# A change to a kernel

A Trainium2 kernel in Tile for eight cores. Each change is traced through the code before it is run; then its result is given, and at the end why.

## The inputs

From the reference program:

~~~python
kernel_name = 'mk_vit_tower_d1_tok_img2048_r4_a6f3b7'
~~~

The reference program's inputs, by name, type and shape, before any split over the cores:

~~~text
x: bfloat16 [16, 192, 64, 2]
L0_tok_log_dt: bfloat16 [192]
L0_tok_B_ri: bfloat16 [192, 64, 2]
L0_tok_inv_A_real: bfloat16 [192, 64]
L0_tok_A_imag: bfloat16 [192, 64]
L0_attn_weight_qkv: bfloat16 [3072, 512]
L0_attn_weight_proj: bfloat16 [512, 2048]
L0_ffn_router_weight: bfloat16 [64, 512]
L0_ffn_router_bias: bfloat16 [64]
L0_ffn_expert_bias: bfloat16 [64, 512]
~~~

## The kernel

This version passes the check below.

~~~python
import math
from contextlib import ExitStack
import ml_dtypes
import numpy as np
from concourse import mybir
from concourse.libnrt import PhysicalAddress
from concourse.replica_groups import get_dma_mask_from_physical, logical_to_physical_core_id
from concourse.kernels.custom_comms.mesh import tile_mesh_alltoall_device, tile_mesh_allgather_device
F32 = mybir.dt.float32
I32 = mybir.dt.int32
I16 = mybir.dt.int16
BF16 = mybir.dt.bfloat16
ACT = mybir.ActivationFunctionType
ALU = mybir.AluOpType
AX = mybir.AxisListType
NCORE = 8
B, H, N, L = 16, 192, 64, 512
HL = H // NCORE
CB = B // NCORE
TOK = CB * H
NA = L // 128
NH, NKV, D = 16, 4, 128
E_ = 64
GROUPS = [list(range(8))]
TWO_PI = 2.0 * math.pi
SIN_SCALE = TWO_PI * (1.0 - 1e-6) / 65536.0
NEG = -1.0e30
EPS = 1e-5
def input_shard_spec():
    ax = ("core_a", "core_b", "hbm")
    return {
        "x": (None, ax, None, None),
        "L0_tok_log_dt": (ax,),
        "L0_tok_B_ri": (ax, None, None),
        "L0_tok_inv_A_real": (ax, None),
        "L0_tok_A_imag": (ax, None),
        "L0_attn_weight_qkv": (ax, None),
        "L0_attn_weight_proj": (None, ax),
    }
NW = HL * 128
NG = 2 * HL * NA
B1, B0 = 8, 16
HM = 16
NM = HM * (B1 + B0)
ND = (HL - HM) * 128
KF, KR = 100, 56
MAGIC = 12582912.0
MAGIC_TURN = MAGIC * 65536.0
def _route(arm):
    rank = arm.logical % NCORE
    phys = [logical_to_physical_core_id(arm.logical - rank + r, arm.node_id_4) for r in range(NCORE)]
    masks = [get_dma_mask_from_physical(p, phys[0]) for p in phys]
    return rank, PhysicalAddress.from_phys(phys[0], node_id=arm.node_id_4), masks
def _tables():
    bf = ml_dtypes.bfloat16
    df = np.zeros((KF, NW + NG), np.float32)
    dr = np.zeros((KR, NM + NG + ND), np.float32)
    for h in range(HL):
        for piece in range(3):
            row = 32 * piece + h
            df[row, NG + h * 128 : NG + (h + 1) * 128] = np.arange(128) - 64
            for g in range(2):
                o = g * HL * NA + h * NA
                df[row, o : o + NA] = 128.0 * np.arange(NA) + 64
        for piece in range(2):
            row = 32 * piece + h
            if h < HM:
                dr[row, h * B1 : (h + 1) * B1] = B0 * np.arange(B1)
                o = HM * B1 + h * B0
                dr[row, o : o + B0] = np.arange(B0)
            else:
                o = NM + NG + (h - HM) * 128
                dr[row, o : o + 128] = np.arange(128)
            for g in range(2):
                o = g * HL * NA + h * NA
                dr[row, NM + o : NM + o + NA] = 128.0 * np.arange(NA)
    df[96, NG:] = 1.0
    df[97, : HL * NA] = 1.0
    df[98, HL * NA : NG] = 1.0
    df[99, NG:] = 1.0
    off = np.zeros((128, 128), np.float32)
    q = 16384.0
    off[96, 0::2] = q
    off[97, 0::2], off[97, 1::2] = q, -q
    off[98, :] = 2 * q
    off[99] = MAGIC
    swap = np.zeros((128, 128), np.float32)
    swap[np.arange(128), np.arange(128) ^ 1] = 1.0
    ident = np.eye(128, dtype=np.float32)
    i = np.arange(128)
    mask0 = np.where(i[None, :] <= i[:, None], 0.0, NEG)
    mask1 = np.where(np.arange(64)[None, :] <= (i % 64)[:, None], 0.0, NEG)
    consts = np.concatenate([ident, off, swap, mask0, mask1], axis=1)
    return df.astype(bf), dr.astype(bf), consts.astype(bf)
def kernel(tc, ins, outs):
    nc = tc.nc
    out = outs[0]
    df_np, dr_np, consts_np = _tables()
    df_d = nc.inline_tensor(df_np)
    dr_d = nc.inline_tensor(dr_np)
    consts_d = nc.inline_tensor(consts_np)
    x, log_dt, B_ri = ins["x"], ins["L0_tok_log_dt"], ins["L0_tok_B_ri"]
    invA, A_im = ins["L0_tok_inv_A_real"], ins["L0_tok_A_imag"]
    wqkv, wproj = ins["L0_attn_weight_qkv"], ins["L0_attn_weight_proj"]
    wr, rb, eb = ins["L0_ffn_router_weight"], ins["L0_ffn_router_bias"], ins["L0_ffn_expert_bias"]
    V, G, A, T = nc.vector, nc.gpsimd, nc.scalar, nc.tensor
    with ExitStack() as st:
        const = st.enter_context(tc.tile_pool(name="const", bufs=1))
        big = st.enter_context(tc.tile_pool(name="big", bufs=1))
        psum = st.enter_context(tc.psum_pool(name="psum", bufs=1))
        ssm_cm = tc.tile_pool(name="ssm", bufs=1)
        ssm = ssm_cm.__enter__()
        def ps(shape, dt, tag, name):
            return psum.tile(shape, dt, tag=tag, bufs={"q": 2, "s": 4, "t": 1, "o": 1}[tag], name=name)
        aim_b = ssm.tile([HL, N], BF16, name="aim_b")
        inv_b = ssm.tile([HL, N], BF16, name="inv_b")
        ldt_b = ssm.tile([HL, 1], BF16, name="ldt_b")
        bri = ssm.tile([HL, N, 2], BF16, name="bri")
        cst = const.tile([128, 576], BF16, name="cst")
        df = ssm.tile([KF, NW + NG], BF16, name="df")
        dr = ssm.tile([KR, NM + NG + ND], BF16, name="dr")
        xin = ssm.tile([128, 3, N * 2], BF16, name="xin")
        wq_nat = ssm.tile([128, 3, 512], BF16, name="wq_nat")
        wp_nat = const.tile([128, 4, 256], BF16, name="wp_nat")
        wr_nat = const.tile([E_, 512], BF16, name="wr_nat")
        rb_t = const.tile([1, E_], BF16, name="rb_t")
        eb_t = const.tile([E_, 512], BF16, name="eb_t")
        nc.sync.dma_start(out=inv_b[:], in_=invA[:, :])
        A.dma_start(out=ldt_b[:], in_=log_dt[:].unsqueeze(1))
        nc.sync.dma_start(out=aim_b[:], in_=A_im[:, :])
        A.dma_start(out=cst[:, 0:256], in_=consts_d[:, 0:256])
        nc.sync.dma_start(out=wr_nat[:], in_=wr[:, :])
        nc.sync.dma_start(out=wq_nat[:], in_=wqkv[:, :].rearrange("(j p) f -> p j f", p=128))
        nc.sync.dma_start(out=dr[:], in_=dr_d[:, :])
        A.dma_start(out=bri[:], in_=B_ri[:, :, :])
        nc.sync.dma_start(out=df[:, 0:1216], in_=df_d[:, 0:1216])
        nc.sync.dma_start(
            out=xin[:],
            in_=x[:, :, :, :].rearrange("c h n r -> (c h) (n r)").rearrange("(j p) f -> p j f", p=128),
        )
        nc.sync.dma_start(out=df[:, 1216:], in_=df_d[:, 1216:])
        nc.sync.dma_start(out=cst[:, 256:], in_=consts_d[:, 256:])
        nc.sync.dma_start(out=wp_nat[:], in_=wproj[:, :].rearrange("(m p) e -> p m e", p=128))
        nc.sync.dma_start(out=rb_t[:], in_=rb[:].unsqueeze(0))
        nc.sync.dma_start(out=eb_t[:], in_=eb[:, :])
        ident = cst[:, 0:128]
        swap = cst[:, 256:384]
        mask0 = cst[:, 384:512]
        mask1 = cst[:, 512:576]
        epst = const.tile([128, 1], F32, name="epst")
        G.memset(epst[:], EPS)
        lr = ssm.tile([KR, 128], BF16, name="lr")
        G.memset(lr[:], 0.0)
        onesd = const.tile([128, 128], BF16, name="onesd")
        G.memset(onesd[:], 1.0 / L)
        ones = const.tile([1, 128], BF16, name="ones")
        G.memset(ones[:], 1.0)
        order = tc.manual_schedule(
            engines={mybir.EngineType.PE, mybir.EngineType.DVE, mybir.EngineType.Activation, mybir.EngineType.Pool}
        )
        order.__enter__()
        warm = ssm.tile([1, 1], F32, name="warm")
        A.activation(warm[:], epst[0:1], ACT.Exp)
        P2 = [HL, N, 2]
        def flat(t):
            return t.rearrange("h n r -> h (n r)")
        def two(ap):
            return ap.unsqueeze(2).broadcast_to(P2)
        dt = ssm.tile([HL, 1], F32, name="dt")
        A.activation(dt[:], ldt_b[:], ACT.Exp)
        eA = ssm.tile(P2, F32, name="eA")
        A.activation(eA[:], two(inv_b[:]), ACT.Exp)
        wrm = const.tile([E_, 1], F32, name="wrm")
        wrc = const.tile([E_, 512], BF16, name="wrc")
        A.activation(wrc[:], wr_nat[:], ACT.Copy, scale=-1.0 / L, accum_out=wrm[:])
        A.activation(wrc[:], wr_nat[:], ACT.Identity, bias=wrm[:])
        wsq = ssm.tile([128, 3], F32, name="wsq")
        wq_c = ssm.tile([128, 3, 512], BF16, name="wq_c")
        A.activation(wq_c[:, 0], wq_nat[:, 0], ACT.Copy, scale=1.0 / L, accum_out=wsq[:, 0:1])
        par = ssm.tile([HL, 5, N, 2], BF16, name="par")
        V.tensor_copy(par[:, 0], ldt_b[:].unsqueeze(2).broadcast_to(P2))
        V.tensor_copy(par[:, 1], two(inv_b[:]))
        V.tensor_copy(par[:, 2, :, 0], aim_b[:])
        V.tensor_scalar(par[:, 2, :, 1], aim_b[:], -1.0, None, op0=ALU.mult)
        lf = ssm.tile([128, 128], BF16, name="lf")
        V.tensor_copy(lf[:], cst[:, 128:256])
        f, fr, re = (ssm.tile(P2, F32, name=n) for n in ("f", "fr", "re"))
        V.tensor_scalar(re[:], eA[:], dt[:], -1.0, op0=ALU.mult, op1=ALU.mult)
        V.tensor_scalar(f[:], two(aim_b[:]), dt[:], 65536.0 / TWO_PI, op0=ALU.mult, op1=ALU.mult)
        rrem = ssm.tile(P2, F32, name="rrem")
        G.tensor_copy(lr[0:HL], flat(re[:]))
        G.tensor_tensor(flat(rrem[:]), flat(re[:]), lr[0:HL], op=ALU.subtract)
        G.tensor_copy(lr[32 : 32 + HL], flat(rrem[:]))
        G.tensor_copy(par[:, 3], two(bri[:, :, 0]))
        G.tensor_copy(par[:, 4, :, 0], bri[:, :, 1])
        G.tensor_scalar(par[:, 4, :, 1], bri[:, :, 1], -1.0, 1.0, op0=ALU.mult, op1=ALU.mult)
        V.tensor_scalar(fr[:], f[:], MAGIC_TURN, MAGIC_TURN, op0=ALU.add, op1=ALU.subtract)
        V.tensor_tensor(fr[:], f[:], fr[:], op=ALU.subtract)
        rem = fr
        for piece in range(3):
            view = lf[32 * piece : 32 * piece + HL, :]
            V.tensor_copy(view, flat(rem[:]))
            if piece < 2:
                nxt = ssm.tile(P2, F32, name=f"rem{piece}")
                V.tensor_tensor(flat(nxt[:]), flat(rem[:]), view, op=ALU.subtract)
                rem = nxt
        prT = ps([128, 5, HL], BF16, "o", "prT")
        for j in range(5):
            T.transpose(prT[:, j], flat(par[:, j]), ident[:HL, :HL])
        wrT = const.tile([128, NA, E_], BF16, name="wrT")
        tp = ps([128, NA, E_], BF16, "t", "tp3")
        for a in range(NA):
            T.transpose(tp[:, a, :], wrc[:, a * 128 : (a + 1) * 128], ident[:E_, :E_])
        def small(name, k=1, dtp=F32):
            return ssm.tile([128, k, HL] if k > 1 else [128, HL], dtp, name=name)
        dtT, eAT, pT = small("dtT"), small("eAT"), small("pT", 3)
        A.activation(dtT[:], prT[:, 0], ACT.Exp)
        A.activation(eAT[:], prT[:, 1], ACT.Exp)
        V.tensor_copy(pT[:], prT[:, 2:5])
        aimT, bT = pT[:, 0], pT[:, 1:3]
        yi = small("yi", 2, I32)
        reT = small("reT")
        V.tensor_tensor(reT[:], eAT[:], dtT[:], op=ALU.mult)
        V.scalar_tensor_tensor(yi[:, 0], aimT, 65536.0 / TWO_PI, dtT[:], op0=ALU.mult, op1=ALU.mult)
        V.scalar_tensor_tensor(yi[:, 1], aimT, 32768.0 / TWO_PI, dtT[:], op0=ALU.mult, op1=ALU.mult)
        th = small("th")
        A.activation(th[:], reT[:], ACT.Tanh, scale=-0.5)
        den, a2 = small("den"), small("a2")
        G.tensor_tensor(den[:], eAT[:], eAT[:], op=ALU.mult)
        G.tensor_tensor(a2[:], aimT, aimT, op=ALU.mult)
        G.tensor_tensor(den[:], den[:], a2[:], op=ALU.add)
        V.tensor_copy(wrT[:], tp[:])
        mm = ssm.tile([128, NM], F32, name="mm")
        gmag = ssm.tile([128, NG], F32, name="gmag")
        mag = ssm.tile([128, HL, B1, B0], BF16, name="mag")
        magf = mag[:].rearrange("p h b c -> p (h b c)")
        for o, n, dst in (
            (0, NM, mm[:]),
            (NM, NG, gmag[:]),
            (NM + NG, 512, magf[:, HM * 128 : HM * 128 + 512]),
            (NM + NG + 512, 512, magf[:, HM * 128 + 512 :]),
        ):
            pr = ps([128, 512], F32, "q", "pr")
            T.matmul(pr[:, :n], lr[:], dr[:, o : o + n], start=True, stop=True)
            A.activation(dst, pr[:, :n], ACT.Exp)
        m1 = mm[:, 0 : HM * B1].rearrange("p (h b) -> p h b", h=HM)
        m0 = mm[:, HM * B1 :].rearrange("p (h b) -> p h b", h=HM)
        for i in range(4):
            hs = slice(4 * i, 4 * i + 4)
            G.tensor_tensor(
                mag[:, hs],
                m1[:, hs].unsqueeze(3).broadcast_to([128, 4, B1, B0]),
                m0[:, hs].unsqueeze(2).broadcast_to([128, 4, B1, B0]),
                op=ALU.mult,
            )
        def low16(ap):
            return ap.bitcast(I16)[..., ::2]
        sn = ssm.tile([128, NW], BF16, name="sn")
        wst = ssm.tile([128, NW], BF16, name="wst")
        def phase(o, n):
            pf = ps([128, 512], F32, "s", "pf")
            T.matmul(pf[:, :n], lf[0:KF, :], df[:, o : o + n], start=True, stop=True)
            return pf
        pfs = {}
        def sine(i):
            pf = pfs.pop(i)
            A.activation(sn[:, i * 512 : (i + 1) * 512], low16(pf[:]), ACT.Sin, scale=SIN_SCALE)
        def weight(eng, i):
            s = slice(i * 512, (i + 1) * 512)
            eng.tensor_tensor(wst[:, s], magf[:, s], sn[:, s], op=ALU.mult)
        V.tensor_reduce(wsq[:, 1:3], wq_nat[:, 1:3], axis=AX.X, op=ALU.add)
        V.tensor_scalar(wsq[:, 1:3], wsq[:, 1:3], 1.0 / L, None, op0=ALU.mult)
        for j in range(3):
            V.tensor_scalar(wq_c[:, j], wq_nat[:, j], wsq[:, j : j + 1], None, op0=ALU.subtract)
        pfg = phase(0, NG)
        ti = ssm.tile([128, NG], I32, name="ti")
        V.tensor_copy(ti[:], pfg[:, :NG])
        A.preload_act_table(ACT.Sin)
        syh = small("syh", 2)
        A.activation(
            syh[:].rearrange("p k h -> p (k h)"),
            low16(yi[:].rearrange("p k h -> p (k h)")),
            ACT.Sin,
            scale=SIN_SCALE,
        )
        gsin = ssm.tile([128, NG], F32, name="gsin")
        A.activation(gsin[:], low16(ti[:]), ACT.Sin, scale=SIN_SCALE)
        pfs[0] = phase(NG, 512)
        sine(0)
        wq_mine = ssm.tile([128, NA, 384], BF16, name="wq_mine")
        for half in range(2):
            tp = ps([128, 2, 512], BF16, "to"[half], "tp")
            for k in range(2):
                for j in range(3):
                    a = half * 2 + k
                    T.transpose(tp[:, k, j * 128 : (j + 1) * 128], wq_c[:, j, a * 128 : (a + 1) * 128], ident)
            (A.copy if half else V.tensor_copy)(wq_mine[:, half * 2 : half * 2 + 2], tp[:, :, 0:384])
        wqT = big.tile([128, NCORE, NA, 384], BF16, name="wqT")
        rx = big.tile([128, NCORE, CB, NA, HL], BF16, name="rx")
        rr = big.tile([128, CB, NCORE, HL], BF16, name="rr")
        wpT = big.tile([128, NCORE, 2, 576], BF16, name="wpT")
        xch = tc.collective(replica_groups=GROUPS, shared_outs=[wqT[:], rx[:], rr[:], wpT[:]], sems=4)
        cc = xch.__enter__()
        def send(i, dst, src, **pattern):
            return i, cc.remote_dma_broadcast_einops(dst, src, remote_sem=cc.sems[i], **pattern)
        def receive(i, inc, dst):
            cc.wait_inc(cc.sems[i], inc, acquire=[dst])
        got_wq = send(
            0, wqT[:].rearrange("p r a e -> p r (a e)"), wq_mine[:].rearrange("p a e -> p (a e)"), repeat="R p f -> S p R f"
        )
        for i in (1, 2):
            pfs[i] = phase(NG + i * 512, 512)
        cT = [ssm.tile([128, B, HL], BF16, name=f"cs{r}") for r in range(2)]
        ct = ps([128, 3, 128], BF16, "o", "ct")
        for j in range(3):
            T.transpose(ct[:, j, :], xin[:, j], ident)
        pfs[3] = phase(NG + 3 * 512, 512)
        sine(1)
        A.copy(cT[0][:].rearrange("p c h -> p (c h)"), ct[:].rearrange("p j q -> p (j q)"))
        weight(G, 0)
        weight(G, 1)
        ct1 = ps([128, B, HL], F32, "t", "ct1")
        T.matmul(ct1[:], swap, cT[0][:], start=True, stop=True)
        for i in (4, 5):
            pfs[i] = phase(NG + i * 512, 512)
        sine(2)
        sine(3)
        A.copy(cT[1][:], ct1[:])
        sine(4)
        sine(5)
        A.preload_act_table_set("natural_log_exp_and_others")
        p, s2, t0 = small("p"), small("s2"), small("t0")
        sy, sh = syh[:, 0], syh[:, 1]
        V.tensor_scalar(p[:], th[:], 1.0, None, op0=ALU.add)
        V.scalar_tensor_tensor(den[:], th[:], 1.0, den[:], op0=ALU.subtract, op1=ALU.mult)
        V.reciprocal(den[:], den[:])
        def b2(ap):
            return ap.unsqueeze(1).broadcast_to([128, 2, HL])
        e1 = small("e1", 2)
        ma, mb, pp, bb, qq = small("ma", 2), small("mb", 2), small("pp", 2), small("bb", 2), small("qq", 2)
        V.scalar_tensor_tensor(bb[:], bT, 2.0, b2(den[:]), op0=ALU.mult, op1=ALU.mult)
        V.scalar_tensor_tensor(s2[:], sh, 2.0, sh, op0=ALU.mult, op1=ALU.mult)
        V.tensor_tensor(e1[:, 1], p[:], sy, op=ALU.mult)
        V.tensor_tensor(t0[:], s2[:], p[:], op=ALU.mult)
        gs = ssm.tile([128, 2, HL, NA], F32, name="gs")
        V.tensor_tensor(gs[:].rearrange("p g h a -> p (g h a)"), gmag[:], gsin[:], op=ALU.mult)
        V.scalar_tensor_tensor(e1[:, 0], th[:], 2.0, t0[:], op0=ALU.mult, op1=ALU.subtract)
        V.tensor_tensor(ma[:], e1[:], b2(eAT[:]), op=ALU.mult)
        V.tensor_tensor(mb[:], e1[:], b2(aimT), op=ALU.mult)
        V.tensor_tensor(pp[:, 0], ma[:, 0], mb[:, 1], op=ALU.subtract)
        V.tensor_tensor(pp[:, 1], mb[:, 0], ma[:, 1], op=ALU.add)
        V.tensor_tensor(ma[:], pp[:], b2(bb[:, 0]), op=ALU.mult)
        V.tensor_tensor(mb[:], pp[:], b2(bb[:, 1]), op=ALU.mult)
        V.tensor_tensor(qq[:, 0], ma[:, 0], mb[:, 1], op=ALU.subtract)
        V.tensor_tensor(qq[:, 1], mb[:, 0], ma[:, 1], op=ALU.add)
        xr = ssm.tile([128, 2, HL, NA], F32, name="xr")
        xi = ssm.tile([128, 2, HL, NA], F32, name="xi")
        g12 = ssm.tile([128, 2, HL, NA], F32, name="g12")
        for dst, k in ((xr, 0), (xi, 1)):
            V.tensor_tensor(
                dst[:],
                gs[:],
                qq[:, k].unsqueeze(1).unsqueeze(3).broadcast_to([128, 2, HL, NA]),
                op=ALU.mult,
            )
        V.tensor_tensor(g12[:, 0], xr[:, 0], xi[:, 1], op=ALU.add)
        V.tensor_tensor(g12[:, 1], xr[:, 1], xi[:, 0], op=ALU.subtract)
        u = ssm.tile([128, 2, HL, NA, B], BF16, name="u")
        def outer(eng, hg, r):
            hs = slice(hg * 8, hg * 8 + 8)
            cv = cT[r][:, :, hs].rearrange("p c h -> p h c").unsqueeze(2).broadcast_to([128, 8, NA, B])
            gv = g12[:, r, hs].unsqueeze(3).broadcast_to([128, 8, NA, B])
            eng.tensor_tensor(u[:, r, hs], cv, gv, op=ALU.mult)
        snd_h = big.tile([128, B, NA, HL], BF16, name="snd_h")
        snd_r = big.tile([128, B, HL], BF16, name="snd_r")
        sq = ssm.tile([128, 3, B, NA, 8], BF16, name="sq")
        def ssm_heads(hg):
            kp = ps([128, 8, NA, B], F32, "s", "kp")
            for h8 in range(8):
                h = hg * 8 + h8
                for r in range(2):
                    T.matmul(
                        kp[:, h8].rearrange("p a c -> p (a c)"),
                        wst[:, h * 128 : (h + 1) * 128],
                        u[:, r, h].rearrange("p a c -> p (a c)"),
                        start=r == 0,
                        stop=r == 1,
                    )
            hv = snd_h[:, :, :, hg * 8 : hg * 8 + 8]
            A.copy(hv.rearrange("p c a h -> p a c h"), kp[:].rearrange("p h a c -> p a c h"))
            return hv
        def norm_sums(hg, src, k, stt, o):
            for a in range(NA):
                T.matmul(
                    stt[:, k, :, o : o + 8], onesd[:], src[:, :, a],
                    start=a == 0, stop=a == NA - 1, skip_group_check=True,
                )
        def norm_scale(stt, hs):
            n = hs.stop - hs.start
            m2, var = (ssm.tile([128, B, n], F32, name=f"{k}{n}") for k in ("m2", "var"))
            A.activation(m2[:], stt[:, 0], ACT.Square)
            V.tensor_tensor(var[:], stt[:, 1], m2[:], op=ALU.subtract)
            A.activation(var[:], var[:], ACT.Ln, bias=epst[:])
            A.activation(snd_r[:, :, hs], var[:], ACT.Exp, scale=-0.5)
        outer(V, 0, 0)
        outer(G, 0, 1)
        outer(G, 2, 0)
        weight(G, 5)
        weight(V, 2)
        outer(V, 1, 0)
        outer(V, 1, 1)
        weight(V, 3)
        h0 = ssm_heads(0)
        weight(V, 4)
        outer(V, 2, 1)
        h1 = ssm_heads(1)
        sttA = ps([128, 2, B, 16], F32, "q", "sttA")
        sttB = ps([128, 2, B, 8], F32, "o", "sttB")
        norm_sums(0, h0, 0, sttA, 0)
        h2 = ssm_heads(2)
        for hg, hv in enumerate((h0, h1, h2)):
            V.tensor_tensor(sq[:, hg], hv, hv, op=ALU.mult)
        norm_sums(0, sq[:, 0], 1, sttA, 0)
        norm_sums(1, h1, 0, sttA, 8)
        norm_sums(1, sq[:, 1], 1, sttA, 8)
        norm_sums(2, h2, 0, sttB, 0)
        norm_sums(2, sq[:, 2], 1, sttB, 0)
        got_x = send(
            1, rx[:].rearrange("p s c a h -> p s (c a h)"), snd_h[:].rearrange("p (s c) a h -> p s (c a h)", c=CB),
            rearrange="R P S F -> S P R F",
        )
        pb, p1s = [[], []], []
        for i in range(2):
            for c in range(CB):
                t = const.tile([128, 4, 64], BF16, name=f"pb{c}{i}")
                G.memset(t[:], 0.0)
                pb[c].append(t)
        for g in range(NKV):
            t = const.tile([128, 2, CB, 192], BF16, name=f"p1_{g}")
            G.memset(t[:, :, 1, 0:64], 0.0)
            p1s.append(t)
        receive(*got_wq, wqT[:])
        norm_scale(sttA, slice(0, 16))
        norm_scale(sttB, slice(16, 24))
        got_r = send(2, rr[:], snd_r[:], rearrange="R p (S c) h -> S p c R h")
        receive(*got_x, rx[:])
        receive(*got_r, rr[:])
        wp_mine = big.tile([128, 2, 576], BF16, name="wp_mine")
        tp = ps([128, 2, 512], BF16, "t", "tp2")
        for k in range(2):
            for m in range(4):
                T.transpose(tp[:, k, m * 128 : (m + 1) * 128], wp_nat[:, m, k * 128 : (k + 1) * 128], ident)
        V.tensor_copy(wp_mine[:, :, 0:512], tp[:])
        rp = ps([128, 2, E_], F32, "s", "rp")
        for k in range(2):
            for m in range(4):
                T.matmul(rp[:, k], wp_nat[:, m, k * 128 : (k + 1) * 128], wrT[:, m], start=m == 0, stop=m == 3)
        A.copy(wp_mine[:, :, 512:576], rp[:])
        rbp = ps([128, E_], F32, "s", "rbp")
        T.matmul(rbp[:], ones[:], rb_t[:], start=True, stop=True)
        rbb = const.tile([128, E_], F32, name="rbb")
        A.copy(rbb[:], rbp[:])
        ssm_cm.__exit__(None, None, None)
        sb = st.enter_context(tc.tile_pool(name="sb", bufs=2, reuse_waits="tile"))
        xT = big.tile([128, NA, TOK], BF16, name="xT")
        rk = rr[:].rearrange("p c r h -> p c (r h)")
        rlo, rhi = rk[:, :, 0:128], rk[:, :, 128:192]
        rq = const.tile([128, 3], F32, name="rq")
        rhc = const.tile([1, CB, 64], BF16, name="rhc")
        def by_token(dst, src):
            for o, n, c, r, h in ((0, 192, 0, 0, 0), (256, 120, 1, 0, 0), (376, 8, 1, 5, 0), (192, 16, 1, 5, 8), (208, 48, 1, 6, 0)):
                if n < HL:
                    G.tensor_copy(dst[:, :, o : o + n], src[:, r, c, :, h : h + n])
                else:
                    G.tensor_copy(
                        dst[:, :, o : o + n].rearrange("p a (r h) -> p a r h", h=HL),
                        src[:, r : r + n // HL, c].rearrange("p r a h -> p a r h"),
                    )
        scale = 1.0 / math.sqrt(D)
        oT = big.tile([128, NH, TOK], BF16, name="oT")
        vs = []
        def project_v():
            for t in range(3):
                vp = ps([128, NKV, D], F32, "q", "vp")
                for a in range(NA):
                    T.matmul(vp[:], xT[:, a, t * 128 : (t + 1) * 128], wqT[:, 1::2, a, 256:384], start=a == 0, stop=a == NA - 1)
                vt = const.tile([128, NKV, D], BF16, name=f"v{t}")
                A.mul(vt[:], vp[:], rq[:, t : t + 1])
                vs.append(vt)
        qkv = []
        for g in range(NKV):
            q0 = const.tile([128, 4, CB, 128], BF16, name=f"q0_{g}")
            q1 = const.tile([128, CB, 4, 64], BF16, name=f"q1_{g}")
            kt = const.tile([128, TOK], BF16, name=f"kt_{g}")
            qkv.append((q0, q1, kt))
        def project(g, i):
            q0, q1, kt = qkv[g]
            blk = g * 6 + i
            pp = ps([128, TOK], F32, "q", "qkp")
            for a in range(NA):
                T.matmul(
                    pp[:].rearrange("p (c r h) -> p c r h", c=CB, r=NCORE),
                    wqT[:, blk // 3, a, (blk % 3) * 128 : (blk % 3 + 1) * 128],
                    rx[:, :, :, a].rearrange("p r c h -> p c r h"),
                    start=a == 0,
                    stop=a == NA - 1,
                )
            v = pp[:].rearrange("p (c s) -> p c s", c=CB)
            lo, hi = v[:, :, 0:128], v[:, :, 128:192]
            if i == 4:
                V.scalar_tensor_tensor(
                    kt[:].rearrange("p (k s) -> p k s", k=3)[:, 0:3:2], lo, scale, rlo, op0=ALU.mult, op1=ALU.mult
                )
                V.scalar_tensor_tensor(
                    kt[:, 128:256].rearrange("p (c s) -> p c s", c=CB), hi, scale, rhi, op0=ALU.mult, op1=ALU.mult
                )
            elif g == 0 and i < 3:
                eng = V.tensor_copy if i % 2 else A.copy
                eng(q0[:, i], lo)
                eng(q1[:, :, i], hi)
            elif i % 2:
                V.tensor_tensor(q0[:, i], lo, rlo, op=ALU.mult)
                V.tensor_tensor(q1[:, :, i], hi, rhi, op=ALU.mult)
            else:
                A.copy(q0[:, i], lo)
                A.copy(q1[:, :, i], hi)
                G.tensor_tensor(q0[:, i], q0[:, i], rlo, op=ALU.mult)
                G.tensor_tensor(q1[:, :, i], q1[:, :, i], rhi, op=ALU.mult)
        class Soft:
            def __init__(self, g, c):
                self.g, self.c = g, c
                self.nm = sb.tile([128, 6], F32, tag="nm", bufs=4, name="nm")
                self.ss = sb.tile([128, 6], F32, tag="ss", bufs=4, name="ss")
                self.rs = sb.tile([128, 6], F32, tag="rs6", bufs=4, name="rs6")
                self.p0 = sb.tile([128, 4, 128], BF16, tag="p0", bufs=4, name="p0")
            def scores0(self):
                q0, _, kt = qkv[self.g]
                ko = self.c * 192 + (0 if self.c == 0 else 64)
                s0 = self.s0 = ps([128, 4, 128], F32, "s", "s0")
                T.matmul(s0[:], ident, mask0.unsqueeze(1).broadcast_to([128, 4, 128]), start=True, stop=False)
                for i in range(4):
                    T.matmul(s0[:, i], q0[:, i, self.c], kt[:, ko : ko + 128], start=False, stop=i == 3)
                V.tensor_reduce(self.nm[:, 0:4], s0[:], axis=AX.X, op=ALU.max, negate=True)
            def scores1(self):
                _, q1, kt = qkv[self.g]
                c = self.c
                mo = 128 if c == 0 else 0
                s1_ = self.s1 = ps([128, 2, 192], F32, "s", "s1_")
                T.matmul(
                    s1_[:, :, mo : mo + 64], ident, mask1.unsqueeze(1).broadcast_to([128, 2, 64]),
                    start=True, stop=False, skip_group_check=True,
                )
                for i in range(2):
                    T.matmul(
                        s1_[:, i], q1[:, c, 2 * i : 2 * i + 2].rearrange("p i s -> p (i s)"), kt[:, c * 192 : c * 192 + 192],
                        start=False, stop=i == 1, skip_group_check=True,
                    )
                V.tensor_reduce(self.nm[:, 4:6], s1_[:], axis=AX.X, op=ALU.max, negate=True)
            def exps0(self):
                for i in range(4):
                    A.activation(
                        self.p0[:, i], self.s0[:, i], ACT.Exp, bias=self.nm[:, i : i + 1], accum_out=self.ss[:, i : i + 1]
                    )
            def exps1(self):
                for i in range(2):
                    A.activation(
                        p1s[self.g][:, i, self.c], self.s1[:, i], ACT.Exp,
                        bias=self.nm[:, 4 + i : 5 + i], accum_out=self.ss[:, 4 + i : 5 + i],
                    )
            def scale0(self):
                p0, rs = self.p0, self.rs
                V.reciprocal(rs[:, 0:4], self.ss[:, 0:4])
                for i in range(4):
                    if i < 3:
                        V.tensor_scalar(p0[:, i], p0[:, i], rs[:, i : i + 1], None, op0=ALU.mult)
                    else:
                        G.tensor_scalar(p0[:, i], p0[:, i], rs[:, i : i + 1], 1.0, op0=ALU.mult, op1=ALU.mult)
            def scale1(self):
                p1, rs, c = p1s[self.g], self.rs, self.c
                V.reciprocal(rs[:, 4:6], self.ss[:, 4:6])
                V.tensor_scalar(p1[:, 0, c], p1[:, 0, c], rs[:, 4:5], None, op0=ALU.mult)
                G.tensor_scalar(p1[:, 1, c], p1[:, 1, c], rs[:, 5:6], 1.0, op0=ALU.mult, op1=ALU.mult)
        def transposed(sm, between=lambda: None):
            g, c = sm.g, sm.c
            p0, p1f = sm.p0, p1s[g][:].rearrange("p i c t -> p i (c t)")
            pt = ps([128, 1024], BF16, "t", "pt")
            for i in range(4):
                T.transpose(pt[:, i * 128 : (i + 1) * 128], p0[:, i], ident)
            ko = 0 if c == 0 else 256
            for i in range(2):
                T.transpose(pt[:, 512 + i * 128 : 640 + i * 128], p1f[:, i, ko : ko + 128], ident)
            for i in range(2):
                T.transpose(pt[:, 768 + i * 128 : 896 + i * 128], p1f[:, i, 128:256], ident)
            pts = sb.tile([128, 768], BF16, tag="pts", bufs=3, name="pts")
            V.tensor_copy(pts[:], pt[:, 0:768])
            between()
            rows = slice(64 * c, 64 * c + 64)
            A.copy(pb[c][g % 2][rows], pt[rows, 768:1024].rearrange("p (i s) -> p i s", i=4))
            return pts
        def values(g, c, pts):
            og = oT[:, 4 * g : 4 * g + 4]
            op = ps([128, 4, 128], F32, "o", "op")
            T.matmul(op[:].rearrange("p i s -> p (i s)"), vs[2 * c][:, g], pts[:, 0:512], start=True, stop=True)
            A.copy(og[:, :, 256 * c : 256 * c + 128], op[:])
            op1 = ps([128, 4, 64], F32, "t", "op1")
            T.matmul(op1[:], vs[1][:, g], pb[c][g % 2][:], start=True, stop=False)
            T.matmul(op1[:], vs[2 * c][:, g], pts[:, 512:768].rearrange("p (i s) -> p i s", i=4), start=False, stop=True)
            V.tensor_copy(og[:, :, 128 + 64 * c : 192 + 64 * c], op1[:])
        every_all = wqT[:].rearrange("p r a e -> p (r a e)").rearrange("p (t r l) -> p t r l", t=3, r=NCORE)
        to0 = tc.collective(replica_groups=GROUPS, shared_outs=[wqT[:]], sems=3)
        lgs, accs = {}, {}
        def proj(t, heads, first=False):
            ts = slice(t * 128, (t + 1) * 128)
            if first:
                lgs[t] = ps([128, E_], F32, "s" if t == 1 else "q", "lg")
                if t < 2:
                    accs[t] = [(ps([128, 512], F32, "s" if t else "q", "acc"), 0, 512)]
                else:
                    accs[t] = [(ps([128, 256], F32, "s", f"acc{o}"), o, 256) for o in (0, 256)]
                for a in range(NA):
                    T.matmul(lgs[t][:], xT[:, a, ts], wrT[:, a], start=a == 0, stop=False, skip_group_check=True)
                    for acc, o, n in accs[t]:
                        if o <= a * 128 < o + n:
                            T.matmul(acc[:, a * 128 - o : (a + 1) * 128 - o], xT[:, a, ts], ident, start=a * 128 == o, stop=False)
            def logits(k):
                T.matmul(
                    lgs[t][:], oT[:, k, ts], wpT[:, k // 2, k % 2, 512:576], start=False, stop=k == NH - 1, skip_group_check=True
                )
            def rows(k, part):
                acc, o, n = part
                T.matmul(acc[:], oT[:, k, ts], wpT[:, k // 2, k % 2, o : o + n], start=False, stop=k == NH - 1)
            if len(accs[t]) == 1:
                for k in heads:
                    rows(k, accs[t][0])
                    logits(k)
            else:
                for part in accs[t]:
                    for k in heads:
                        rows(k, part)
                    if part is accs[t][0]:
                        for k in heads:
                            logits(k)
        def ffn(t):
            parts, lg = accs[t], lgs[t]
            w = lambda shape, name, dtp=F32: sb.tile(shape, dtp, tag=name, name=name)
            st6, mv, rs = w([128, 2, 6], "st6"), w([128, 2], "mv"), w([128, 1], "rs")
            for i, (acc, o, n) in enumerate(parts):
                V.bn_stats(st6[:, i], acc[:])
            V.bn_aggr(mv[:], st6[:, 0 : len(parts)])
            A.activation(rs[:], mv[:, 1:2], ACT.Ln, bias=epst[:])
            A.activation(rs[:], rs[:], ACT.Exp, scale=-0.5)
            yield
            lo, t8 = w([128, E_], "lo"), w([128, 8], "t8")
            V.scalar_tensor_tensor(lo[:], lg[:], rs[:], rbb[:], op0=ALU.mult, op1=ALU.add)
            V.max(t8[:], lo[:])
            nmx, e, z, e8, sk = w([128, 1], "nmx"), w([128, E_], "e"), w([128, 1], "z"), w([128, 8], "e8"), w([128, 1], "sk")
            V.tensor_scalar(nmx[:], t8[:, 0:1], -1.0, None, op0=ALU.mult)
            A.activation(e[:], lo[:], ACT.Exp, bias=nmx[:], accum_out=z[:])
            A.activation(e8[:], t8[:], ACT.Exp, bias=nmx[:], accum_out=sk[:])
            mr = w([128, E_], "mr")
            V.match_replace(mr[:], t8[:], lo[:], -3.0e38)
            yield
            rz, rsS, al, be = (w([128, 1], n) for n in ("rz", "rsS", "al", "be"))
            wf = w([128, E_], "wf", BF16)
            V.scalar_tensor_tensor(wf[:], mr[:], -2.9e38, e[:], op0=ALU.is_lt, op1=ALU.mult)
            V.reciprocal(rz[:], z[:])
            V.scalar_tensor_tensor(rsS[:], sk[:], rz[:], rs[:], op0=ALU.mult, op1=ALU.mult)
            yield
            wp_ = ps([E_, 128], BF16, "t", "wp_")
            T.transpose(wp_[:], wf[:], ident)
            wT = w([E_, 128], "wT", BF16)
            V.tensor_copy(wT[:], wp_[:])
            pe = ps([128, 512], F32, "o", "pe")
            T.matmul(pe[:], wT[:], eb_t[:], start=True, stop=True)
            V.tensor_scalar(al[:], rsS[:], 1.0, None, op0=ALU.add)
            V.scalar_tensor_tensor(be[:], rsS[:], -1.0, mv[:, 0:1], op0=ALU.mult, op1=ALU.mult)
            base = w([128, 512], "base")
            for acc, o, n in parts:
                A.activation(base[:, o : o + n], acc[:], ACT.Identity, scale=al[:], bias=be[:])
            yield
            mine = sb.tile([128, 512], BF16, tag="mine", bufs=3, name="mine")
            V.scalar_tensor_tensor(mine[:], pe[:], rz[:], base[:], op0=ALU.mult, op1=ALU.add)
            every = every_all[:, t]
            for arm in tc.SwitchCoreId([mybir.EngineType.Pool]):
                rank, pa, masks = _route(arm)
                if rank == 0:
                    if t == 0:
                        link.wait_entry_barrier(synchronizes=[wqT[:]])
                    link.wait_inc(link.sems[t], sum(m.bit_count() for m in masks[1:]), acquire=[every])
                else:
                    link.remote_dma(
                        every[:, rank], mine[:], remote_sem=link.sems[t],
                        pid=pa.pnc, routing_id=pa.rid, dma_engine_mask=masks[rank],
                    )
            ov = out[:, :, :].rearrange("(r c) h l -> c h r l", c=CB)
            for src, rs_ in ((mine[:].unsqueeze(1), slice(0, 1)), (every[:, 1:], slice(1, NCORE))):
                if t == 0:
                    nc.sync.dma_start(out=ov[0, 0:128, rs_], in_=src)
                elif t == 2:
                    nc.sync.dma_start(out=ov[1, 0:128, rs_], in_=src)
                else:
                    nc.sync.dma_start(out=ov[0, 128:192, rs_], in_=src[0:64])
                    nc.sync.dma_start(out=ov[1, 128:192, rs_], in_=src[64:128])
        def drain(gen):
            for _ in gen:
                pass
        for i in (0, 1, 2, 3, 4):
            project(0, i)
        q0, q1, _ = qkv[0]
        V.tensor_tensor(q0[:, 0:3], q0[:, 0:3], rlo.unsqueeze(1).broadcast_to([128, 3, CB, 128]), op=ALU.mult)
        V.tensor_tensor(q1[:, :, 0:3], q1[:, :, 0:3], rhi.unsqueeze(2).broadcast_to([128, CB, 3, 64]), op=ALU.mult)
        by_token(xT, rx)
        got_wp = send(
            3, wpT[:].rearrange("p r k e -> p r (k e)"), wp_mine[:].rearrange("p k e -> p (k e)"), repeat="R p f -> S p R f"
        )
        receive(*got_wp, wpT[:])
        xch.__exit__(None, None, None)
        A.copy(rhc[:], rhi[0:1])
        rqp = ps([128, 3], F32, "o", "rqp")
        for i, m in enumerate((rlo[0:1, 0], rhc[:].rearrange("p c s -> p (c s)"), rlo[0:1, 1])):
            T.matmul(rqp[:, i : i + 1], m, ones[0:1, 0:1], start=True, stop=True)
        A.copy(rq[:], rqp[:])
        def heads(t, a, b):
            return lambda: proj(t, range(a, b), first=a == 0)
        fill = [(lambda g=g, i=i: project(g, i)) for g in range(1, NKV) for i in (4, 0, 1, 2, 3)]
        fill += [heads(t, a, a + 3) for t in range(2) for a in (0, 3, 6, 9)]
        counts = [(3, 1), (1, 1), (2, 1), (1, 1), (2, 1), (1, 1), (1, 1), (2, 1)]
        def take(n):
            for _ in range(n):
                fill.pop(0)()
        units = [(g, c) for g in range(NKV) for c in range(CB)]
        sms = [Soft(*units[n]) for n in range(2)]
        sms[0].scores0()
        sms[0].scores1()
        sms[0].exps0()
        sms[0].exps1()
        take(2)
        sms[1].scores0()
        sms[1].scores1()
        for n, (g, c) in enumerate(units):
            last = n == len(units) - 1
            sm = sms[n]
            sm.scale0()
            sm.scale1()
            if n == 0:
                take(counts[n][0])
                project_v()
            if not last:
                sms[n + 1].exps0()
            if n:
                take(counts[n][0])
            if last:
                proj(0, range(12, 16))
                f0, f1, f2 = ffn(0), ffn(1), ffn(2)
            pts = transposed(sm)
            if not last:
                sms[n + 1].exps1()
            if n + 2 < len(units):
                sms.append(Soft(*units[n + 2]))
                sms[-1].scores0()
                sms[-1].scores1()
            if last:
                link = to0.__enter__()
                next(f0)
            take(counts[n][1])
            values(g, c, pts)
        next(f0)
        proj(1, range(12, 16))
        proj(2, range(0, 4), first=True)
        next(f0)
        next(f0)
        proj(2, range(4, 8))
        next(f1)
        next(f1)
        drain(f0)
        proj(2, range(8, 12))
        next(f1)
        proj(2, range(12, 16))
        next(f1)
        next(f2)
        drain(f1)
        drain(f2)
        to0.__exit__(None, None, None)
        order.__exit__(None, None, None)
~~~

## The check

Each version is built for the chip and then run in the instruction-level simulator with its race detector on. The run must end, and the outputs must be finite and agree with the reference within bounds. A version can fail by a data race, a semaphore race, a deadlock, NaN or inf, wrong values, a read of memory that it has not written, or a refusal by the build. The simulator fills memory that was never written with NaN and refuses most reads of bytes that still belong to an earlier tile. Tile gives a tile its slot at its first write; tiles of one tag take their slots in the order in which the code first writes them, while other ready work may be reordered; a deadlock over slots is found when the kernel is built.

## Change 1, to the kernel above

~~~diff
--- before.py
+++ after.py
@@ -204,7 +204,32 @@
                 nxt = ssm.tile(P2, F32, name=f"rem{piece}")
                 V.tensor_tensor(flat(nxt[:]), flat(rem[:]), view, op=ALU.subtract)
                 rem = nxt
-        prT = ps([128, 5, HL], BF16, "o", "prT")
+        wqT = big.tile([128, 3, NCORE, NA, 128], BF16, name="wqT")
+        rx = big.tile([128, NCORE, CB, NA, HL], BF16, name="rx")
+        rr = big.tile([128, CB, NCORE, HL], BF16, name="rr")
+        wpT = big.tile([128, NCORE, 2, 576], BF16, name="wpT")
+        xch = tc.collective(replica_groups=GROUPS, shared_outs=[wqT[:], rx[:], rr[:], wpT[:]], sems=6)
+        cc = xch.__enter__()
+        def send(i, dst, src, **pattern):
+            return i, cc.remote_dma_broadcast_einops(dst, src, remote_sem=cc.sems[i], **pattern)
+        def receive(i, inc, dst):
+            cc.wait_inc(cc.sems[i], inc, acquire=[dst])
+        wq_mine = ssm.tile([128, 3, NA, 128], BF16, name="wq_mine")
+        tps, got_wq = {}, []
+        def wq_turn(j):
+            tps[j] = ps([128, NA, 128], BF16, "oto"[j], "tp")
+            for a in range(NA):
+                T.transpose(tps[j][:, a], wq_c[:, j, a * 128 : (a + 1) * 128], ident)
+        def wq_send(j):
+            got_wq.append(
+                send(
+                    3 + j, wqT[:, j].rearrange("p r a e -> p r (a e)"), wq_mine[:, j].rearrange("p a e -> p (a e)"),
+                    repeat="R p f -> S p R f",
+                )
+            )
+        def centre(j):
+            V.tensor_scalar(wq_c[:, j], wq_nat[:, j], wsq[:, j : j + 1], None, op0=ALU.subtract)
+        prT = ps([128, 5, HL], BF16, "s", "prT")
         for j in range(5):
             T.transpose(prT[:, j], flat(par[:, j]), ident[:HL, :HL])
         wrT = const.tile([128, NA, E_], BF16, name="wrT")
@@ -213,6 +238,8 @@
             T.transpose(tp[:, a, :], wrc[:, a * 128 : (a + 1) * 128], ident[:E_, :E_])
         def small(name, k=1, dtp=F32):
             return ssm.tile([128, k, HL] if k > 1 else [128, HL], dtp, name=name)
+        centre(0)
+        wq_turn(0)
         dtT, eAT, pT = small("dtT"), small("eAT"), small("pT", 3)
         A.activation(dtT[:], prT[:, 0], ACT.Exp)
         A.activation(eAT[:], prT[:, 1], ACT.Exp)
@@ -229,6 +256,7 @@
         G.tensor_tensor(den[:], eAT[:], eAT[:], op=ALU.mult)
         G.tensor_tensor(a2[:], aimT, aimT, op=ALU.mult)
         G.tensor_tensor(den[:], den[:], a2[:], op=ALU.add)
+        V.tensor_copy(wq_mine[:, 0], tps[0][:])
         V.tensor_copy(wrT[:], tp[:])
         mm = ssm.tile([128, NM], F32, name="mm")
         gmag = ssm.tile([128, NG], F32, name="gmag")
@@ -246,6 +274,10 @@
         m1 = mm[:, 0 : HM * B1].rearrange("p (h b) -> p h b", h=HM)
         m0 = mm[:, HM * B1 :].rearrange("p (h b) -> p h b", h=HM)
         for i in range(4):
+            if i == 1:
+                wq_send(0)
+            elif i == 3:
+                wq_send(1)
             hs = slice(4 * i, 4 * i + 4)
             G.tensor_tensor(
                 mag[:, hs],
@@ -270,9 +302,10 @@
             eng.tensor_tensor(wst[:, s], magf[:, s], sn[:, s], op=ALU.mult)
         V.tensor_reduce(wsq[:, 1:3], wq_nat[:, 1:3], axis=AX.X, op=ALU.add)
         V.tensor_scalar(wsq[:, 1:3], wsq[:, 1:3], 1.0 / L, None, op0=ALU.mult)
-        for j in range(3):
-            V.tensor_scalar(wq_c[:, j], wq_nat[:, j], wsq[:, j : j + 1], None, op0=ALU.subtract)
+        centre(1)
+        centre(2)
         pfg = phase(0, NG)
+        wq_turn(1)
         ti = ssm.tile([128, NG], I32, name="ti")
         V.tensor_copy(ti[:], pfg[:, :NG])
         A.preload_act_table(ACT.Sin)
@@ -286,32 +319,15 @@
         gsin = ssm.tile([128, NG], F32, name="gsin")
         A.activation(gsin[:], low16(ti[:]), ACT.Sin, scale=SIN_SCALE)
         pfs[0] = phase(NG, 512)
+        wq_turn(2)
+        V.tensor_copy(wq_mine[:, 1], tps[1][:])
         sine(0)
-        wq_mine = ssm.tile([128, NA, 384], BF16, name="wq_mine")
-        for half in range(2):
-            tp = ps([128, 2, 512], BF16, "to"[half], "tp")
-            for k in range(2):
-                for j in range(3):
-                    a = half * 2 + k
-                    T.transpose(tp[:, k, j * 128 : (j + 1) * 128], wq_c[:, j, a * 128 : (a + 1) * 128], ident)
-            (A.copy if half else V.tensor_copy)(wq_mine[:, half * 2 : half * 2 + 2], tp[:, :, 0:384])
-        wqT = big.tile([128, NCORE, NA, 384], BF16, name="wqT")
-        rx = big.tile([128, NCORE, CB, NA, HL], BF16, name="rx")
-        rr = big.tile([128, CB, NCORE, HL], BF16, name="rr")
-        wpT = big.tile([128, NCORE, 2, 576], BF16, name="wpT")
-        xch = tc.collective(replica_groups=GROUPS, shared_outs=[wqT[:], rx[:], rr[:], wpT[:]], sems=4)
-        cc = xch.__enter__()
-        def send(i, dst, src, **pattern):
-            return i, cc.remote_dma_broadcast_einops(dst, src, remote_sem=cc.sems[i], **pattern)
-        def receive(i, inc, dst):
-            cc.wait_inc(cc.sems[i], inc, acquire=[dst])
-        got_wq = send(
-            0, wqT[:].rearrange("p r a e -> p r (a e)"), wq_mine[:].rearrange("p a e -> p (a e)"), repeat="R p f -> S p R f"
-        )
+        A.copy(wq_mine[:, 2], tps[2][:])
+        wq_send(2)
         for i in (1, 2):
             pfs[i] = phase(NG + i * 512, 512)
         cT = [ssm.tile([128, B, HL], BF16, name=f"cs{r}") for r in range(2)]
-        ct = ps([128, 3, 128], BF16, "o", "ct")
+        ct = ps([128, 3, 128], BF16, "t", "ct")
         for j in range(3):
             T.transpose(ct[:, j, :], xin[:, j], ident)
         pfs[3] = phase(NG + 3 * 512, 512)
@@ -319,7 +335,7 @@
         A.copy(cT[0][:].rearrange("p c h -> p (c h)"), ct[:].rearrange("p j q -> p (j q)"))
         weight(G, 0)
         weight(G, 1)
-        ct1 = ps([128, B, HL], F32, "t", "ct1")
+        ct1 = ps([128, B, HL], F32, "o", "ct1")
         T.matmul(ct1[:], swap, cT[0][:], start=True, stop=True)
         for i in (4, 5):
             pfs[i] = phase(NG + i * 512, 512)
@@ -395,13 +411,13 @@
                     stt[:, k, :, o : o + 8], onesd[:], src[:, :, a],
                     start=a == 0, stop=a == NA - 1, skip_group_check=True,
                 )
-        def norm_scale(stt, hs):
-            n = hs.stop - hs.start
-            m2, var = (ssm.tile([128, B, n], F32, name=f"{k}{n}") for k in ("m2", "var"))
-            A.activation(m2[:], stt[:, 0], ACT.Square)
-            V.tensor_tensor(var[:], stt[:, 1], m2[:], op=ALU.subtract)
+        def norm_scale():
+            m2, var = (ssm.tile([128, B, HL], F32, name=k) for k in ("m2", "var"))
+            for stt, hs in ((sttA, slice(0, 16)), (sttB, slice(16, 24))):
+                A.activation(m2[:, :, hs], stt[:, 0], ACT.Square)
+                V.tensor_tensor(var[:, :, hs], stt[:, 1], m2[:, :, hs], op=ALU.subtract)
             A.activation(var[:], var[:], ACT.Ln, bias=epst[:])
-            A.activation(snd_r[:, :, hs], var[:], ACT.Exp, scale=-0.5)
+            A.activation(snd_r[:], var[:], ACT.Exp, scale=-0.5)
         outer(V, 0, 0)
         outer(G, 0, 1)
         outer(G, 2, 0)
@@ -439,9 +455,9 @@
             t = const.tile([128, 2, CB, 192], BF16, name=f"p1_{g}")
             G.memset(t[:, :, 1, 0:64], 0.0)
             p1s.append(t)
-        receive(*got_wq, wqT[:])
-        norm_scale(sttA, slice(0, 16))
-        norm_scale(sttB, slice(16, 24))
+        for j in range(3):
+            receive(*got_wq[j], wqT[:, j])
+        norm_scale()
         got_r = send(2, rr[:], snd_r[:], rearrange="R p (S c) h -> S p c R h")
         receive(*got_x, rx[:])
         receive(*got_r, rr[:])
@@ -483,7 +499,7 @@
             for t in range(3):
                 vp = ps([128, NKV, D], F32, "q", "vp")
                 for a in range(NA):
-                    T.matmul(vp[:], xT[:, a, t * 128 : (t + 1) * 128], wqT[:, 1::2, a, 256:384], start=a == 0, stop=a == NA - 1)
+                    T.matmul(vp[:], xT[:, a, t * 128 : (t + 1) * 128], wqT[:, 2, 1::2, a], start=a == 0, stop=a == NA - 1)
                 vt = const.tile([128, NKV, D], BF16, name=f"v{t}")
                 A.mul(vt[:], vp[:], rq[:, t : t + 1])
                 vs.append(vt)
@@ -500,7 +516,7 @@
             for a in range(NA):
                 T.matmul(
                     pp[:].rearrange("p (c r h) -> p c r h", c=CB, r=NCORE),
-                    wqT[:, blk // 3, a, (blk % 3) * 128 : (blk % 3 + 1) * 128],
+                    wqT[:, blk % 3, blk // 3, a],
                     rx[:, :, :, a].rearrange("p r c h -> p c r h"),
                     start=a == 0,
                     stop=a == NA - 1,
@@ -606,7 +622,7 @@
             T.matmul(op1[:], vs[1][:, g], pb[c][g % 2][:], start=True, stop=False)
             T.matmul(op1[:], vs[2 * c][:, g], pts[:, 512:768].rearrange("p (i s) -> p i s", i=4), start=False, stop=True)
             V.tensor_copy(og[:, :, 128 + 64 * c : 192 + 64 * c], op1[:])
-        every_all = wqT[:].rearrange("p r a e -> p (r a e)").rearrange("p (t r l) -> p t r l", t=3, r=NCORE)
+        every_all = wqT[:].rearrange("p j r a e -> p (j r a e)").rearrange("p (t r l) -> p t r l", t=3, r=NCORE)
         to0 = tc.collective(replica_groups=GROUPS, shared_outs=[wqT[:]], sems=3)
         lgs, accs = {}, {}
         def proj(t, heads, first=False):
@@ -704,11 +720,13 @@
         def drain(gen):
             for _ in gen:
                 pass
-        for i in (0, 1, 2, 3, 4):
+        for i in (0, 1, 2):
             project(0, i)
         q0, q1, _ = qkv[0]
         V.tensor_tensor(q0[:, 0:3], q0[:, 0:3], rlo.unsqueeze(1).broadcast_to([128, 3, CB, 128]), op=ALU.mult)
         V.tensor_tensor(q1[:, :, 0:3], q1[:, :, 0:3], rhi.unsqueeze(2).broadcast_to([128, CB, 3, 64]), op=ALU.mult)
+        project(0, 3)
+        project(0, 4)
         by_token(xT, rx)
         got_wp = send(
             3, wpT[:].rearrange("p r k e -> p r (k e)"), wp_mine[:].rearrange("p k e -> p (k e)"), repeat="R p f -> S p R f"
~~~

### Trace

1. The hunks, in order.
- Hunk 1: `wqT` becomes `[128, 3, NCORE, NA, 128]`. The four receive tiles, `xch` (now `sems=6`), `send` and `receive` move up. `wq_mine` becomes `[128, 3, NA, 128]`. The helpers `wq_turn` (PSUM tags "o", "t", "o"), `wq_send` (semaphores 3, 4, 5) and `centre` appear, and `prT` goes to tag "s".
- Hunk 2: `centre(0)` and `wq_turn(0)` go before `dtT`.
- Hunk 3: `V.tensor_copy(wq_mine[:, 0], tps[0][:])` goes before the `wrT` copy.
- Hunk 4: `wq_send(0)` and `wq_send(1)` go inside the Pool `mag` loop, at i = 1 and i = 3.
- Hunk 5: `centre(1)`, `centre(2)`, then `wq_turn(1)` after `pfg`.
- Hunk 6: `wq_turn(2)`, the copies of pieces 1 and 2, and `wq_send(2)`. `ct` goes to tag "t".
- Hunk 7: `ct1` goes to tag "o".
- Hunk 8: one `norm_scale` with full-width `m2` and `var`.
- Hunk 9: three receives of `wqT[:, j]`.
- Hunks 10 to 12: new `wqT` indices in `project_v`, `project` and `every_all`.
- Hunk 13: `project(0, 3)` and `project(0, 4)` come after the two DVE products.

2. Names and operands in hunk 1. `wq_turn` reads `wq_c`, `wq_nat`, `wsq` and `ident`, all made above. The transpose output `[128, 4, 128]` BF16 is 1024 bytes per partition and fits one 2 KiB bank. The input dtype equals the output dtype, as a transpose requires. The `small` helper is not used before its definition. `wq_c[:, 0]` is first written by the ScalarE Copy that yields `wsq[:, 0:1]`, and `centre(0)` then overwrites it, so piece 0 is sound.

3. PSUM tags. Tag "o" (one slot): `tps[0]`, freed by the copy to `wq_mine[:, 0]`; then `tps[2]`, freed by `A.copy(wq_mine[:, 2], tps[2][:])`; then `ct1`, freed by `A.copy(cT[1][:], ct1[:])`; then `sttB`. Tag "t" (one slot): `tp3`, freed by the `wrT` copy; `tps[1]`, freed by the copy to `wq_mine[:, 1]`; `ct`; later `tp2`. On PE the order is `wq_turn(0)`, the `pr` matmuls, `pfg`, `wq_turn(1)`, `pfs[0]`, `wq_turn(2)`. On DVE the piece-0 copy and the `wrT` copy precede `centre(1)`. Each reuse needs only a release that is earlier in code, so no slot cycle arises. The name `tp` still means `tp3` at the `wrT` copy, because `wq_turn` stores into `tps`.

4. Tag "s" (four slots): `prT`, `pfg`, `pfs[0]`, `pfs[1]`, then `pfs[2]` reuses `prT`'s slot. Its readers are the `dtT` and `eAT` activations and the `pT` copy, all far earlier. This closes.

5. Source of `wq_send(0)`. It is traced at i = 1 of the `mag` loop. Its bytes are `wq_mine[:, 0]`, written by `V.tensor_copy(wq_mine[:, 0], tps[0][:])`, which stands above `V.tensor_copy(wrT[:], tp[:])` and so above the loop. A RAW dependency exists, and the send waits for it.

6. Source of `wq_send(1)`. The loop runs i = 0: one `G.tensor_tensor`; i = 1: send piece 0, then the product; i = 2: product; i = 3: `elif i == 3: wq_send(1)`, then the product. That call executes `send(4, wqT[:, 1]..., wq_mine[:, 1]...)`. Who has written `wq_mine[:, 1]` by then? The only writer is `V.tensor_copy(wq_mine[:, 1], tps[1][:])` in hunk 6, after `wq_turn(2)`. Its source comes from `wq_turn(1)`, which follows `pfg`, and `tps[1]` does not even exist as a key while the loop runs. `centre(1)` is also below the loop.

7. Could the schedule still put the copy first? Dependencies are tracked in the order in which instructions are traced. At the send no earlier access wrote those bytes, so no RAW edge is made. The later copy sees an earlier reader and gets a WAR edge: it waits for the send. `tc.manual_schedule` covers Pool and DVE and is in force here. So the order is send first, copy second, and the copy cannot feed the send.

8. What do the bytes hold? `wq_mine` is one `ssm` tile of 3 × 4 × 128 × 2 = 3072 bytes per partition. Only its first 1024 bytes have been written, by the piece-0 copy. The 1024 bytes of piece 1 were never written under this tile, so the send reads fill. Every core runs the same code, so every core broadcasts 128 × 1024 unwritten bytes into `wqT[:, 1]`.

9. Consequence if the read itself were let through: `project(g, i)` uses `wqT[:, blk % 3, blk // 3, a]`; with g = 0, i = 1 gives blk % 3 = 1. NaN would reach the `wqT[:, 1]` operand of this matmul. That is a later symptom of the same read.

10. Source of `wq_send(2)`. It follows `A.copy(wq_mine[:, 2], tps[2][:])` directly, so it closes.

11. Semaphores. `wq_send(0)` uses index 3, and `got_wp = send(3, ...)` uses index 3 too; index 0 is idle. Could a `wpT` increment meet the wait for `wqT[:, 0]`? A core issues its `wpT` send after `receive(*got_r, rr[:])`, which needs every peer's `snd_r`. On a peer, `got_r = send(2, ...)` is written after its three `wqT` receives. If sends and waits share the Pool queue, all peers have passed the index-3 wait first. The engine that `wait_inc` and the broadcast use is not printed, so this place stays possible only.

12. Remaining index changes. `project_v` takes `wqT[:, 2, 1::2, a]`: block g·6+5 gives row 2g+1, piece 2, which matches the old `256:384` of odd r. `every_all` flattens 3·8·4·128 = 12288 = 3·8·512 elements. `norm_scale` writes heads 0 to 16 and 16 to 24 of `var` before the whole-tile Ln. In hunk 13 the two products touch only `0:3`, already written by `project(0, 0..2)`. All of these agree.

13. Weighing. The read in step 6 occurs on every core and every schedule, early, before any receive; the shared semaphore in step 11 is at most possible and later. The forecast is that the piece-1 broadcast is caught as a read of never-written SBUF, with NaN in the outputs as the fallback symptom.

Verdict before the run: it reads memory that it has not written, or goes out of bounds (chance of passing: 3 in 100).

### Result

The version read memory that it had not written, or went out of bounds.

~~~text
concourse.bass_interp.WorkerFailure: Worker process crashed during simulation: 1 (exit code 1), 2 (exit code 1), 4 (exit code 1), 5 (exit code 1), 6 (exit code 1), 7 (exit code 1)
Worker 1 raised RuntimeError: Attempt to read data for sbuf tensor wq_mine_195 (id: 42) accessed memory that's uninitialized
(The other workers' errors are in this exception's `raised`, and on stderr.)
~~~

## Trying a fix

Steps 6 to 8 of the trace already found this fault: the message names `wq_mine`, whose piece 1 `wq_send(1)` reads at i = 3, before its copy is traced. A repair must trace the copy first. The slip of step 11, semaphore 3 shared with `wpT`, is mended with idle index 0.

~~~diff
--- before.py
+++ after.py
@@ -277,6 +277,4 @@
             if i == 1:
                 wq_send(0)
-            elif i == 3:
-                wq_send(1)
             hs = slice(4 * i, 4 * i + 4)
             G.tensor_tensor(
@@ -322,4 +320,5 @@
         wq_turn(2)
         V.tensor_copy(wq_mine[:, 1], tps[1][:])
+        wq_send(1)
         sine(0)
         A.copy(wq_mine[:, 2], tps[2][:])
@@ -730,5 +729,5 @@
         by_token(xT, rx)
         got_wp = send(
-            3, wpT[:].rearrange("p r k e -> p r (k e)"), wp_mine[:].rearrange("p k e -> p (k e)"), repeat="R p f -> S p R f"
+            0, wpT[:].rearrange("p r k e -> p r (k e)"), wp_mine[:].rearrange("p k e -> p (k e)"), repeat="R p f -> S p R f"
         )
         receive(*got_wp, wpT[:])
~~~

The piece-1 send now depends on the copy that fills its bytes, and `got_wq` keeps the order 0, 1, 2. Pool waits there for DVE, whose copy needs only earlier PE and DVE work, so no cycle arises. The six sends use six different indices. No tile grows. The remaining risk is a second fault in the early `xch` entry or the per-piece receives, which the first crash hid. Chance of passing: 85 in 100.

The patched version passed the check.

The run confirms that the patched version ends with agreeing values; it was not run on a chip. The patch cures the read. It gives up sending piece 1 amid the `mag` products; raising the `V.tensor_reduce` and `V.tensor_scalar` that fill `wsq[:, 1:3]`, then `centre(1)`, `wq_turn(1)` and the copy, above the loop is another place to mend (not run). No run tested the index change alone. The forecast's "needs only earlier PE and DVE work" is false: `A.activation(dst, pr[:, :n], ACT.Exp)` frees tag "q" slots for PE matmuls before `wq_turn(1)`.

## Why change 1 failed

Deciding rule, from Tile's tracking: dependencies follow the order in which the code is traced, so a send is ordered after a write only if that write is traced first.

In the original kernel the single send followed both `wq_mine` copies, and that protected it.

A chip would be harmed: it would broadcast whatever those bytes held into `wqT[:, 1]`, which `project` reads for queries and keys (not run).

The trace in hindsight. Step 6 decided it, with step 7 closing the reordering question.

Step 11 holds a false sentence: "A core issues its `wpT` send after `receive(*got_r, rr[:])`, which needs every peer's `snd_r`". `wait_inc` executes nothing by default and holds no engine; later accesses of the acquired buffer wait. So "all peers have passed the index-3 wait first" does not follow either. On Pool, `by_token(xT, rx)` does read `rx` before that send, but it does not show that every peer's piece-0 increments have landed on a third core. The shared index 3 therefore stayed an open hazard. Step 2 has a harmless slip: `wq_turn` reads only `wq_c` and `ident`, while `wq_nat` and `wsq` are read by `centre`.

The patched version has no such sharing: `wpT` uses index 0. Whether index 3 would have been reported is not run.

To carry over. When a send is split into pieces and moved among earlier work, check that each piece's last writer stands above its send in the code, because a write traced later only waits for the send and cannot feed it.
